# A change to a kernel

A Trainium2 kernel in raw Bass. Each change is traced through the code before it is run; then its result is given, and at the end why.

## The inputs

From the reference program:

~~~python
kernel_name = 'mk_hybrid_d4_jaxref_r8_f7e7f6'
~~~

The reference program's inputs, by name, type and shape:

~~~text
L0_attn_a_x: float32 [8, 256, 128]
L0_attn_a_ln1_w: float32 [6, 128]
L0_attn_a_ln1_b: float32 [6, 128]
L0_attn_a_wq: float32 [6, 128, 128]
L0_attn_a_wk: float32 [6, 128, 128]
L0_attn_a_wv: float32 [6, 128, 128]
L0_attn_a_wo: float32 [6, 128, 128]
L0_attn_a_bo: float32 [6, 128]
L0_attn_a_ln2_w: float32 [6, 128]
L0_attn_a_ln2_b: float32 [6, 128]
L0_attn_a_w1: float32 [6, 128, 512]
L0_attn_a_w2: float32 [6, 512, 128]
L0_attn_b_Wq: float32 [1, 128, 128]
L0_attn_b_Wk: float32 [1, 128, 128]
L0_attn_b_Wv: float32 [1, 128, 128]
L0_attn_b_Wg: float32 [128, 128]
L0_attn_b_Wo: float32 [128, 128]
L0_attn_b_gn_gamma: float32 [128]
L0_attn_b_gn_beta: float32 [128]
L0_ffn_wqkv: float32 [2, 128, 1536]
L0_ffn_q_scale: float32 [2, 64]
L0_ffn_k_scale: float32 [2, 64]
L0_ffn_wo: float32 [2, 512, 128]
L0_ffn_ln_g: float32 [2, 128]
L0_ffn_ln_b: float32 [2, 128]
L0_ffn_w1: float32 [2, 128, 682]
L0_ffn_b1: float32 [2, 682]
L0_ffn_w2: float32 [2, 341, 128]
L0_ffn_b2: float32 [2, 128]
L1_attn_a_ln1_g: float32 [128]
L1_attn_a_ln1_b: float32 [128]
L1_attn_a_ln2_g: float32 [128]
L1_attn_a_ln2_b: float32 [128]
L1_attn_a_rms_in_w: float32 [128]
L1_attn_a_Wq: float32 [128, 128]
L1_attn_a_Wk: float32 [128, 128]
L1_attn_a_Wv: float32 [128, 256]
L1_attn_a_conv_q_w: float32 [128, 4]
L1_attn_a_conv_k_w: float32 [128, 4]
L1_attn_a_conv_v_w: float32 [256, 4]
L1_attn_a_Wa: float32 [128, 4]
L1_attn_a_dt_bias: float32 [4]
L1_attn_a_A_log: float32 [4]
L1_attn_a_Wb: float32 [128, 4]
L1_attn_a_Wg: float32 [128, 256]
L1_attn_a_o_norm_w: float32 [64]
L1_attn_a_Wo: float32 [256, 128]
L1_attn_a_W2: float32 [128, 128]
L1_attn_a_b2: float32 [128]
L1_attn_b_w: float32 [128, 512]
L1_attn_b_u: float32 [128, 512]
L1_attn_b_bias: float32 [512]
L1_ffn_W: float32 [128, 128]
L1_ffn_b: float32 [128]
L1_ffn_lora_down: float32 [4, 100]
L1_ffn_lora_up: float32 [50, 4]
L1_ffn_down_aux: float32 [100, 128]
L1_ffn_up_aux: float32 [128, 50]
L2_attn_a_w_in: float32 [128, 256]
L2_attn_a_b_in: float32 [256]
L2_attn_a_w_gx: float32 [8, 32, 16]
L2_attn_a_b_gx: float32 [128]
L2_attn_a_w_ga: float32 [8, 32, 16]
L2_attn_a_b_ga: float32 [128]
L2_attn_a_a_real_param: float32 [128]
L2_attn_a_a_imag_param: float32 [128]
L2_attn_a_w_out: float32 [256, 128]
L2_attn_a_b_out: float32 [128]
L2_attn_b_W_qkv: float32 [384, 128]
L2_attn_b_b_qkv: float32 [384]
L2_ffn_W_r: float32 [128, 128]
L2_ffn_W_k: float32 [128, 128]
L2_ffn_W_v: float32 [128, 128]
L2_ffn_mu_r: float32 [128]
L2_ffn_mu_k: float32 [128]
L3_attn_a_in_proj_w: float32 [512, 128]
L3_attn_a_in_proj_b: float32 [512]
L3_attn_a_conv_w: float32 [256, 4]
L3_attn_a_conv_b: float32 [256]
L3_attn_a_A_log: float32 [16, 256]
L3_attn_a_D: float32 [256]
L3_attn_a_x_proj_w: float32 [96, 256]
L3_attn_a_dt_proj_w: float32 [256, 64]
L3_attn_a_dt_proj_b: float32 [256]
L3_attn_a_out_proj_w: float32 [128, 256]
L3_attn_a_out_proj_b: float32 [128]
L3_attn_b_W_q: float32 [128, 128]
L3_attn_b_W_k: float32 [128, 128]
L3_attn_b_W_v: float32 [128, 128]
L3_attn_b_W_o: float32 [128, 128]
L3_ffn_Wc: float32 [128, 32, 4]
L3_ffn_bc: float32 [32, 4]
L3_ffn_W1: float32 [32, 4, 128, 32]
L3_ffn_b1: float32 [32, 4, 32]
L3_ffn_W2: float32 [32, 4, 128, 32]
L3_ffn_b2: float32 [32, 4, 128]
~~~

## The kernel

This version passes the check below. Parts that the changes do not touch are left out, as marked.

~~~python
from contextlib import ExitStack
import numpy as np
import concourse.bass as bass
from concourse import mybir
F32 = mybir.dt.float32
ALU = mybir.AluOpType
ACT = mybir.ActivationFunctionType
AX = mybir.AxisListType.X
P = 128
SEQS = 8
LEN = 256
TOK = SEQS * LEN
# ... lines 13 to 16 left out
LN_EPS = 1e-5
# ... lines 18 to 26 left out
    def sb(self, name, shape):
        return self.stack.enter_context(self.nc.sbuf_tensor(f"{self.name}_{name}", shape, F32))
# ... lines 29 to 36 left out
class LayerNorm:
    def __init__(self, K, st, prefix, affine=False):
        self.K, self.affine = K, affine
# ... lines 40 to 44 left out
        nc, K = self.K.nc, self.K
# ... lines 46 to 69 left out
    def dve(self, dve, k, src, out, weight=None, bias=None):
# ... lines 71 to 75 left out
        for j in range(NJ):
# ... lines 77 to 80 left out
            if self.affine:
                dve.wait_ge(self.scaled, at(k, j))
                nc.vector.tensor_scalar(out[:, toks(j)], self.xc[:, toks(j)], weight, bias, ALU.mult, ALU.add)\
                    .then_inc(self.norm_ready, 1)
def _log1p_series(degree=5):
    top = 1.0 / 9
    nodes = top / 2 * (1 + np.cos(np.pi * (np.arange(degree + 1) + 0.5) / (degree + 1)))
# ... lines 88 to 90 left out
PI_IN = float(np.nextafter(np.float32(np.pi), np.float32(0)))
class Attention:
    def __init__(self, K, st, groups, heads, dv, scale, prefix="att_", sim_banks=lambda g: 2 * (g % 2),
                 moved_banks=4, o_bank=lambda g: 6 + g % 2):
        self.K, self.groups, self.G, self.dv, self.scale = K, groups, heads, dv, scale
# ... lines 96 to 132 left out
    def exps(self, act, base, g):
        act.wait_ge(self.max_ready, base + (g + 1))
        n = self.groups[g][1] * P
        for h in range(self.G):
            a = self.K.nc.scalar.activation(self.s[:, g % 3, h, 0:n], self.s[:, g % 3, h, 0:n], ACT.Exp,
                                            bias=self.stat[:, g % 4, 0, h:h + 1],
                                            accum_out=self.stat[:, g % 4, 1, h:h + 1])
        a.then_inc(self.p_ready, 1)
    def copy(self, act, base, g):
# ... lines 142 to 145 left out
        self.K.nc.scalar.activation(self.pt[:, g % 2, 0:m.shape[1]], m, ACT.Copy).then_inc(self.pt_copied, 1)
# ... lines 147 to 197 left out
def linear_attention_stage(K, depth=6):
    nc = K.nc
    HD, HEADS, CH = 16, 8, 4
    st = Stage(nc, "linattn")
# ... lines 202 to 205 left out
     st.x_done) = st.signals(
# ... lines 207 to 233 left out
    with nc.Block() as block:
# ... lines 235 to 316 left out
        def _(act):
            nc.scalar.preload_act_table_set("natural_log_exp_and_others")
            outer.act(act, 0)
            with act.Fori(0, depth) as l:
                inner.act(act, 2 * l)
                for j in range(NJ):
                    act.wait_ge(st.k_max, at(l, j))
                    for s in range(SPW):
                        a = nc.scalar.activation(ke[:, toks(SPW * j + s, LEN)], K.ps[:, 4 + j, toks(s, LEN)], ACT.Exp,
                                                 bias=kst[:, j, 0, s:s + 1], accum_out=kst[:, j, 1, s:s + 1])
# ... lines 327 to 329 left out
                for j in range(NJ):
                    act.wait_ge(st.v_ready, at(l, j))
                    nc.scalar.activation(vt[:, toks(j)], K.ps[:, j, :], ACT.Copy).then_inc(st.v_copied, 1)
                for j in range(NJ):
                    act.wait_ge(st.q_moved, at(l, j))
                    nc.scalar.activation(qt[:, toks(j)], K.ps[:, j, :], ACT.Copy).then_inc(st.q_copied, 1)
# ... lines 336 to 343 left out
                for c in range(CH):
                    for j in range(NJ):
                        act.wait_ge(st.hid_ready, at(CH * l + c, j))
                        nc.scalar.activation(leak[:, toks(j)], K.ps[:, j, :], ACT.Copy, scale=0.01)\
                            .then_inc(st.hid_leak, 1)
        @block.vector
        def _(dve):
            outer.dve(dve, 0, K.x, y)
            dve.wait_ge(outer.norm_ready, NJ)
            dve.sem_inc(st.y_ready, NJ)
            with dve.Fori(0, depth) as l:
                dve.wait_ge(st.wa_ready, 16 * l + 16)
                inner.dve(dve, 2 * l, y, h, ln1w, ln1b)
                for j in range(NJ):
# ... lines 358 to 361 left out
                    nc.vector.tensor_tensor(grouped(qs[:, toks(j)]), grouped(K.ps[:, j, :]),
                                            qst[:, j, 0:heads].unsqueeze(2).to_broadcast([P, heads, HD]),
                                            ALU.subtract).then_inc(st.q_shift, 1)
# ... lines 365 to 411 left out
def window_attention_stage(K, tag):
# ... lines 413 to 418 left out
    st = Stage(nc, f"window{tag}")
# ... lines 420 to 422 left out
     st.sh2_low, st.sh2_high, st.hid_a, st.hid_g, st.gelu_done, st.hid_done, st.mlp_ready, st.x_done) = st.signals(
# ... lines 424 to 460 left out
    hn = K.ln_xc
    gl, hid = qk[:, 0:3, :], [qk[:, 3:6, :], qk[:, 6:9, :]]
    seqs = lambda ap: ap.rearrange("p (s n) -> p s n", n=LEN)
# ... lines 464 to 487 left out
    with nc.Block() as block:
# ... lines 489 to 502 left out
        def _(pe):
            outer.pe(pe, 0, K.x, lambda j: None)
            with pe.Fori(0, DEPTH) as l:
                base, pair = l * att.n, lambda n: l * NJ + n
                def lin(n, i):
                    k = pair(n)
                    if i == 0:
                        pe.wait_ge(st.sh_low, k + 1)
                        pe.wait_ge(st.sh_high, k + 1)
                    if i >= depth(n):
                        pe.wait_ge(st.lin_read, k * 8 + (i + 1 - depth(n)))
                        pe.wait_ge(st.rot_read, k * 8 + (i + 1 - depth(n)))
                    for a in range(2):
                        mm = nc.tensor.matmul(K.ps[:, lin_bank(n, i) + a, :], wqk[i][a], sh[:, :],
                                              start=True, stop=True)
                    mm.then_inc(st.lin_ready, 1)
# ... lines 519 to 543 left out
                for i in range(2 * QC):
                    lin(0, i)
# ... lines 546 to 552 left out
                    v(0, t)
                pe.wait_ge(st.v_copied, pair(0) * TPW + TPW)
                pe.wait_ge(st.qk_done, pair(0) * 8 + 8)
                att.scores(pe, base, 0)
# ... lines 557 to 567 stand in the diff
                        att.values(pe, base, g)
                    norm(n + 1, GP - 1)
                    pe.wait_ge(st.lin_read, pair(n + 1) * 8 + 8)
                    pe.wait_ge(st.rot_read, pair(n + 1) * 8 + 8)
# ... lines 572 to 620 left out
        def _(act):
            nc.scalar.preload_act_table_set("natural_log_exp_and_others")
            outer.act(act, 0)
            with act.Fori(0, DEPTH) as l:
                nc.scalar.preload_act_table_set("natural_log_exp_and_others")
                base, pair = l * att.n, lambda n: l * NJ + n
                def shift_low(n):
                    act.wait_ge(st.y_ready, pair(n) + 1)
                    nc.scalar.activation(sh[0:64, :], tokens(y[0:64], n), ACT.Copy).then_inc(st.sh_low, 1)
                def shift2_low(n):
                    act.wait_ge(st.y_attn, pair(n) + 1)
                    nc.scalar.activation(tokens(sh2[0:64], n), tokens(ya[0:64], n), ACT.Copy).then_inc(st.sh2_low, 1)
                def square(n, i):
                    act.wait_ge(st.lin_ready, pair(n) * 8 + (i + 1))
                    if i >= NB:
                        act.wait_ge(st.qk_done, pair(n) * 8 + (i + 1 - NB))
                    nc.scalar.activation(sq[:, i % NB, :], K.ps[:, lin_bank(n, i), :], ACT.Square)\
                        .then_inc(st.sq_ready, 1)
                def inverse(n, i):
# ... lines 640 to 643 left out
                    nc.scalar.activation(r, r, ACT.Exp, scale=-0.5, bias=K.ln_shift).then_inc(st.rn_ready, 1)
                def copy_v(n, t):
                    act.wait_ge(st.v_ready, pair(n) * TPW + (t + 1))
                    nc.scalar.activation(vt[:, t, :], K.ps[:, v_bank(n, t), :], ACT.Copy).then_inc(st.v_copied, 1)
                def copy_output(n):
                    for c in range(QC):
                        act.wait_ge(st.o_turned, pair(n) * QC + (c + 1))
                        nc.scalar.activation(of[:, c, :], K.ps[:, c, :], ACT.Copy).then_inc(st.o_moved, 1)
                shift_low(0)
                for i in range(2 * QC + LAG):
                    if i < 2 * QC:
                        square(0, i)
                    if i >= LAG:
                        inverse(0, i - LAG)
                for t in range(TPW):
                    copy_v(0, t)
                shift_low(1)
# ... lines 661 to 668 stand in the diff
                            att.exps(act, base, GP * n + i + 1)
                    inverse(n + 1, GP - 2)
                    copy_v(n + 1, 0)
                    copy_v(n + 1, 1)
# ... lines 673 to 689 left out
                for j in range(NJ):
                    for c, (a, m) in enumerate(HC):
# ... lines 692 to 694 left out
                        nc.scalar.activation(gl[0:m, c, :], K.ps[0:m, c, :], ACT.Gelu, bias=b1g[c])\
# ... lines 696 to 715 left out
        def _(dve):
            outer.dve(dve, 0, K.x, y)
            dve.wait_ge(outer.norm_ready, NJ)
            dve.sem_inc(st.y_ready, NJ)
            dve.wait_ge(st.edge, 1)
            dve.wait_ge(st.tabs_ready, 16)
            with dve.Fori(0, DEPTH) as l:
# ... lines 723 to 735 left out
                def rotate(n, i):
                    k, b, kind = pair(n), lin_bank(n, i), 2 * (i // QC)
                    table = lambda a: tab[:, kind + a, :].unsqueeze(1).to_broadcast([P, SPW, LEN])
                    dve.wait_ge(st.tab_ready, l + 1)
                    dve.wait_ge(st.lin_ready, k * 8 + (i + 1))
                    if i >= NB:
                        dve.wait_ge(st.qk_done, k * 8 + (i + 1 - NB))
                    nc.vector.tensor_tensor(seqs(part[:, i % NB, 1, :]), seqs(K.ps[:, b + 1, :]), table(1),
                                            ALU.mult).then_inc(st.rot_read, 1)
                    dve.wait_ge(st.sq_ready, k * 8 + (i + 1))
                    nc.vector.tensor_tensor(seqs(part[:, i % NB, 0, :]), seqs(K.ps[:, b, :]), table(0),
                                            ALU.mult).then_inc(st.lin_read, 1)
# ... lines 748 to 761 left out
                for i in range(2 * QC + 1):
                    if i < 2 * QC:
                        rotate(0, i)
                    if i >= 1:
                        guard(0, i - 1)
                shift_high(1)
# ... lines 768 to 776 stand in the diff
                    guard(n + 1, GP - 1)
                    if n + 2 < NJ:
                        shift_high(n + 2)
                    att.mask_and_max(dve, base, GP * (n + 1))
# ... lines 781 to 809 left out
def window_attention_first(K):
    window_attention_stage(K, 0)
def window_attention_second(K):
    window_attention_stage(K, 1)
def retention_stage(K):
    nc = K.nc
    st = Stage(nc, "retention")
# ... lines 817 to 819 left out
     st.out_ready, st.x_done) = st.signals(
# ... lines 821 to 832 left out
    with nc.Block() as block:
# ... lines 834 to 876 left out
        def _(act):
            nc.scalar.preload_act_table_set("natural_log_exp_and_others")
            outer.act(act, 0)
            for j in range(NJ):
                act.wait_ge(st.v_ready, j + 1)
                nc.scalar.activation(vt[:, toks(j)], K.ps[:, 4 + j, :], ACT.Copy).then_inc(st.v_copied, 1)
            for j in range(NJ):
                act.wait_ge(st.q_ready, j + 1)
                nc.scalar.activation(qf[:, toks(j)], K.ps[:, j, :], ACT.Copy).then_inc(st.q_copied, 1)
# ... lines 886 to 889 left out
            nc.scalar.activation(co[:, 0, :], mv[:, :, 1], ACT.Ln, bias=K.eps_gn).then_inc(st.gn_log, 1)
# ... lines 891 to 893 left out
            for s in range(SEQS):
                act.wait_ge(st.gate_done, s // SPW + 1)
                seq = toks(s, LEN)
                nc.scalar.activation(ret[:, seq], ret[:, seq], ACT.Identity, scale=co[:, 1, s:s + 1],
                                     bias=co[:, 2, s:s + 1]).then_inc(st.gn_done, 1)
        @block.vector
        def _(dve):
# ... lines 901 to 911 left out
            for j in range(NJ):
                dve.wait_ge(st.ret_ready, j + 1)
                seqs = lambda ap: ap.rearrange("p (s n) -> p s n", n=LEN)
                nc.vector.tensor_tensor(seqs(ret[:, toks(j)]), seqs(K.ps[:, j, :]),
# ... lines 916 to 940 left out
def gated_delta_stage(K):
    nc = K.nc
    H, KD, VD, CC, PAD = 4, 32, 64, 2, 3
# ... lines 944 to 946 left out
    st = Stage(nc, "delta")
# ... lines 948 to 958 left out
     st.w2_ready, st.gelu, st.x_sum, st.x_done) = st.signals(
# ... lines 960 to 981 left out
    upto, after = ct[:, 0:P], ct[:, P:2 * P]
# ... lines 983 to 995 left out
    rep_b, rep_g = K.ln_xc, K.ln_sq
# ... lines 997 to 1005 left out
    seqs = lambda ap: ap.rearrange("p (s n) -> p s n", n=LEN)
# ... lines 1007 to 1011 left out
    with nc.Block() as block:
# ... lines 1013 to 1017 left out
        def _(pe):
            outer.pe(pe, 0, K.x, lambda j: None)
            inner.pe(pe, 0, y, lambda j: pe.wait_ge(outer.norm_ready, at(0, j)))
            for j in range(NJ):
                pe.wait_ge(st.rms_sq, j + 1)
                nc.tensor.matmul(K.ps[:, j, :], K.mean_mat, K.ln_sq[:, toks(j)], start=True, stop=True)\
# ... lines 1024 to 1040 left out
            for i in range(2):
                for j in range(NJ):
# ... lines 1043 to 1045 left out
                    nc.tensor.matmul(K.ps[:, j, :], head32, (K.ln_xc, K.ln_sq)[i][:, toks(j)], start=True, stop=True)\
# ... lines 1047 to 1153 left out
            for c in range(CC):
                for j in range(NJ):
                    pe.wait_ge(st.on_sq, at(c, j))
                    nc.tensor.matmul(K.ps[:, 4 * c + j, :], K.half_ones, (K.ln_xc, K.ln_sq)[c][:, toks(j)],
# ... lines 1158 to 1174 left out
        def _(act):
# ... lines 1176 to 1179 left out
            for j in range(NJ):
                act.wait_ge(inner.norm_ready, at(0, j))
                nc.scalar.activation(K.ln_sq[:, toks(j)], h[:, toks(j)], ACT.Square).then_inc(st.rms_sq, 1)
            for j in range(NJ):
                act.wait_ge(st.rms_ready, j + 1)
                nc.scalar.activation(K.ln_sq[:, toks(j)], K.ps[:, j, :], ACT.Ln, bias=K.eps_rms).then_inc(st.rms_log, 1)
            for j in range(NJ):
                act.wait_ge(st.rms_log, j + 1)
                nc.scalar.activation(K.ln_sq[:, toks(j)], K.ln_sq[:, toks(j)], ACT.Exp, scale=-0.5)\
# ... lines 1189 to 1191 left out
            for i in range(4):
                for j in range(NJ):
# ... lines 1194 to 1196 left out
                    nc.scalar.activation(xi[i % 2][:, SPW * j:SPW * (j + 1), PAD:],
                                         seqs(K.ps[:, 4 * ((i + 1) % 2) + j, :]), ACT.Copy).then_inc(st.x_in, 1)
# ... lines 1199 to 1204 left out
            for i in range(2):
                for j in range(NJ):
                    act.wait_ge(st.silu_done, i + 1)
                    nc.scalar.activation((K.ln_xc, K.ln_sq)[i][:, toks(j)], cv[i][:, toks(j)], ACT.Square)\
                        .then_inc(st.l2_sq, 1)
            for i in range(2):
                for j in range(NJ):
                    act.wait_ge(st.l2_ready, at(i, j))
                    nc.scalar.activation((K.ln_xc, K.ln_sq)[i][:, toks(j)], K.ps[:, j, :], ACT.Ln, bias=K.eps_rms)\
                        .then_inc(st.l2_log, 1)
            for i in range(2):
                for j in range(NJ):
                    act.wait_ge(st.l2_log, at(i, j))
                    r = (K.ln_xc, K.ln_sq)[i][:, toks(j)]
# ... lines 1219 to 1230 left out
            with act.Fori(0, SEQS) as b:
                seq = bass.ds(b * LEN, LEN)
                nc.scalar.activation(ks[:, :], kf[:, seq], ACT.Copy)
                nc.scalar.activation(kbs[:, :], kb[:, seq], ACT.Copy)
                nc.scalar.activation(qs[:, :], qf[:, seq], ACT.Copy)
                nc.scalar.activation(kts[:, :], k_tm[:, bass.ds(b * 2, 1), :].rearrange("p a n -> p (a n)"), ACT.Copy)\
# ... lines 1237 to 1240 left out
                for lv in range(1, LEVELS):
                    for u in range(2):
                        act.wait_ge(st.y_ready, b * (2 * LEVELS) + (2 * lv + u + 1))
                        nc.scalar.activation(ym[:, u], bank4(K.ps[:, u, :]), ACT.Copy).then_inc(st.y_copied, 1)
                for u in range(2):
                    act.wait_ge(st.d_ready, b * 2 + (u + 1))
                    nc.scalar.activation(dl[:, u, :], K.ps[:, (6, 1)[u], 0:H * VD], ACT.Copy).then_inc(st.d_copied, 1)
# ... lines 1248 to 1257 left out
            for c in range(CC):
                for j in range(NJ):
                    act.wait_ge(st.on_ready, at(c, j))
                    nc.scalar.activation((K.ln_xc, K.ln_sq)[c][:, toks(j)], K.ps[:, 4 * c + j, :], ACT.Ln,
                                         scale=1.0 / VD, bias=K.eps_rms).then_inc(st.on_log, 1)
# ... lines 1263 to 1274 left out
            for j in range(NJ):
                act.wait_ge(st.w2_ready, j + 1)
                nc.scalar.activation(kf[:, toks(j)], K.ps[:, j, :], ACT.Gelu, bias=b2).then_inc(st.gelu, 1)
# ... lines 1278 to 1301 left out
        def _(dve):
# ... lines 1303 to 1386 left out
            with dve.Fori(0, SEQS) as b:
# ... lines 1388 to 1396 left out
                for u in range(2):
                    dve.wait_ge(st.bm_done, b * (2 * LEVELS) + (u + 1))
                    nc.vector.tensor_tensor(xt[:, u], heads(K.ident), bm[:, 0, u], ALU.subtract).then_inc(st.xt_new, 1)
# ... lines 1400 to 1422 left out
                nc.vector.tensor_tensor(rr[:, :], v_tm[:, bass.ds(b * 2 + 1, 1), :].rearrange("p a v -> p (a v)"),
                                        ksd[:, :], ALU.subtract).then_inc(st.r_done, 1)
# ... lines 1425 to 1449 left out
def lora_linear_stage(K, tag):
    nc = K.nc
    st = Stage(nc, f"lora{tag}")
    (st.w_ready, st.t1_ready, st.t1_copied, st.t2_ready, st.t2_copied, st.delta_ready,
     st.weff_ready, st.out_ready, st.x_done) = st.signals(
# ... lines 1455 to 1457 left out
    w_t, down_t, down_aux, up_t, upaux_t, bias = (
# ... lines 1459 to 1462 left out
    with nc.Block() as block:
# ... lines 1464 to 1486 left out
        def _(dve):
# ... lines 1488 to 1495 left out
            for j in range(NJ):
                dve.wait_ge(st.out_ready, j + 1)
                nc.vector.scalar_tensor_tensor(K.x[:, toks(j)], K.ps[:, j, :], bias, K.x[:, toks(j)],
                                               ALU.add, ALU.add).then_inc(st.x_done, 1)
    st.end()
def lora_linear_first(K):
    lora_linear_stage(K, 0)
def lora_linear_second(K):
    lora_linear_stage(K, 1)
def lstm_stage(K):
    nc = K.nc
    st = Stage(nc, "lstm")
    (st.w_ready, st.gates_ready, st.gates_done, st.tanh_done, st.c_part, st.c_new, st.c_tanh,
     st.h_ready) = st.signals(
# ... lines 1510 to 1514 left out
    bias = [wt[:, 1024 + g:1025 + g] for g in range(4)]
# ... lines 1516 to 1519 left out
    hs = st.sb("hs", [P, SEQS, LEN])
    with nc.Block() as block:
# ... lines 1522 to 1525 left out
        def _(pe):
            pe.wait_ge(st.w_ready, 16)
            outer.pe(pe, 0, K.x, lambda j: None)
            for s in range(SEQS):
# ... lines 1530 to 1539 left out
                if s > 0:
                    pe.wait_ge(st.h_ready, s)
                    for g in range(4):
                        nc.tensor.matmul(K.ps[:, 4 * (s % 2) + g, 0:LEN], u[g], hs[:, s - 1, :],
                                         start=False, stop=True).then_inc(st.gates_ready, 1)
        @block.scalar
        def _(act):
# ... lines 1547 to 1549 left out
            for s in range(SEQS):
                for g, f in ((0, ACT.Sigmoid), (1, ACT.Sigmoid), (2, ACT.Sigmoid), (3, ACT.Tanh)):
# ... lines 1552 to 1554 left out
                    nc.scalar.activation(gate[:, g, :], K.ps[:, 4 * (s % 2) + g, 0:LEN], f, bias=bias[g])\
# ... lines 1556 to 1559 left out
        def _(dve):
            outer.dve(dve, 0, K.x, K.h)
            for s in range(SEQS):
# ... lines 1563 to 1572 left out
                nc.vector.tensor_tensor(hs[:, s, :], gate[:, 2, :], tc[:, :], ALU.mult).then_inc(st.h_ready, 1)
            dve.wait_ge(st.h_ready, SEQS)
            nc.vector.tensor_tensor(K.x[:, :], K.x[:, :], hs[:, :, :].rearrange("p s n -> p (s n)"), ALU.add)
    st.end()
TWO_PI_HI = float(np.float32(6.28125))
TWO_PI_LO = float(np.float32(2 * np.pi - 6.28125))
ROUND = float(1.5 * 2 ** 23)
def lru_stage(K):
    nc = K.nc
    st = Stage(nc, "lru")
    (st.w_ready, st.sp_e, st.sp_d, st.sp_r, st.sp_s, st.sp_z, st.sp_h, st.decay_col, st.xh_ready,
# ... lines 1584 to 1586 left out
     st.rot_d, st.rotated, st.scanned, st.out_ready, st.x_done, st.hrot_done) = st.signals(
        "w_ready sp_e sp_d sp_r sp_s sp_z sp_h decay_col xh_ready xh_done gate_ready gate_done xg "
        "logr_done r_done e2 om norm_log norm_done masked theta phi turn0 turn1 turn2 turn3 half "
        "sin_done cos_sq cos_done xn rot_a rot_b rot_c rot_d rotated scanned out_ready x_done "
# ... lines 1591 to 1611 left out
    ta, tb = K.ln_xc, K.ln_sq
    with nc.Block() as block:
# ... lines 1614 to 1639 left out
        def _(act):
# ... lines 1641 to 1645 left out
            for j in range(NJ):
                for c in range(2):
                    act.wait_ge(st.xh_ready, 2 * j + c + 1)
                    nc.scalar.activation(xh[:, c, toks(j)], K.ps[:, 4 * c + j, :], ACT.Identity, bias=b_in[c])\
                        .then_inc(st.xh_done, 1)
            for j in range(NJ):
                for g in range(2):
                    act.wait_ge(st.gate_ready, 2 * j + g + 1)
                    nc.scalar.activation((gx, ga)[g][:, toks(j)], K.ps[:, 4 * g + j, :], ACT.Sigmoid, bias=b_gate[g])\
# ... lines 1655 to 1669 left out
        def _(dve):
# ... lines 1671 to 1699 left out
            for s in range(SEQS):
                nc.vector.tensor_tensor_scan(ph[:, toks(s, LEN)], K.one.to_broadcast([P, LEN]),
                                             tn[:, toks(s, LEN)], 0.0, ALU.mult, ALU.add).then_inc(st.phi, 1)
            dve.wait_ge(st.phi, SEQS)
            nc.vector.tensor_scalar(tn[:, :], ph[:, :], 1.0 / (2 * np.pi), ROUND, ALU.mult, ALU.add)\
                .then_inc(st.turn0, 1)
            dve.wait_ge(st.turn0, 1)
            nc.vector.tensor_scalar(tn[:, :], tn[:, :], ROUND, None, ALU.subtract).then_inc(st.turn1, 1)
# ... lines 1708 to 1739 left out
            nc.vector.tensor_tensor(gx[:, :], gx[:, :], tn[:, :], ALU.subtract).then_inc(st.rotated, 1)
            dve.wait_ge(st.rotated, 2)
            dve.wait_ge(st.masked, 1)
            nc.vector.tensor_tensor_scan(ta[:, :], r[:, :], nrm[:, :], 0.0, ALU.mult, ALU.add).then_inc(st.scanned, 1)
            nc.vector.tensor_tensor_scan(tb[:, :], r[:, :], gx[:, :], 0.0, ALU.mult, ALU.add).then_inc(st.scanned, 1)
            dve.wait_ge(st.scanned, 2)
# ... lines 1746 to 1750 left out
            nc.vector.tensor_tensor(xh[:, 0, :], nrm[:, :], gx[:, :], ALU.subtract).then_inc(st.hrot_done, 1)
# ... lines 1752 to 1758 left out
def channel_mix_stage(K, tag):
    nc = K.nc
    st = Stage(nc, f"chmix{tag}")
    (st.w_ready, st.omm_ready, st.prev_ready, st.prev_edge, st.mixed, st.r_ready, st.r_gate,
     st.k_ready, st.k_relu, st.k_sq, st.v_ready, st.out_gated, st.x_done) = st.signals(
# ... lines 1764 to 1775 left out
    with nc.Block() as block:
# ... lines 1777 to 1793 left out
        def _(act):
# ... lines 1795 to 1797 left out
            for j in range(NJ):
                for i in range(2):
                    act.wait_ge(outer.norm_ready, at(0, j))
                    seqs = h[:, toks(j)].rearrange("p (s n) -> p s n", n=LEN)
                    dst = prev[:, i, toks(j)].rearrange("p (s n) -> p s n", n=LEN)
                    act.wait_ge(st.prev_edge, 1)
                    nc.scalar.activation(dst[:, :, 1:LEN], seqs[:, :, 0:LEN - 1], ACT.Copy, scale=omm[:, i:i + 1])\
# ... lines 1805 to 1838 left out
def channel_mix_first(K):
    channel_mix_stage(K, 0)
def channel_mix_second(K):
    channel_mix_stage(K, 1)
def causal_attention_stage(K):
    nc = K.nc
    st = Stage(nc, "causal")
    (st.w_ready, st.qk_ready, st.qk_done, st.v_ready, st.v_copied, st.o_turned, st.x_done) = st.signals(
        "w_ready qk_ready qk_done v_ready v_copied o_turned x_done")
# ... lines 1848 to 1850 left out
    bias = [wt[:, 384 + i:385 + i] for i in range(3)]
# ... lines 1852 to 1863 left out
    with nc.Block() as block:
# ... lines 1865 to 1891 left out
        def _(act):
# ... lines 1893 to 1895 left out
            for i in range(2):
                for j in range(NJ):
                    act.wait_ge(st.qk_ready, at(i, j))
                    nc.scalar.activation(qk[:, i, toks(j)], K.ps[:, 4 * i + j, :], ACT.Identity, bias=bias[i])\
                        .then_inc(st.qk_done, 1)
            for j in range(NJ):
                act.wait_ge(st.v_ready, j + 1)
                nc.scalar.activation(vt[:, toks(j)], K.ps[:, j, :], ACT.Copy).then_inc(st.v_copied, 1)
            att.act(act, 0)
        @block.vector
        def _(dve):
# ... lines 1907 to 1909 left out
            for j in range(NJ):
                dve.wait_ge(st.o_turned, j + 1)
                nc.vector.scalar_tensor_tensor(K.x[:, toks(j)], K.ps[:, j, :], bias[2], K.x[:, toks(j)],
                                               ALU.add, ALU.add).then_inc(st.x_done, 1)
    st.end()
def mamba_stage(K):
    nc = K.nc
    NS, DTR, CC, PAD = 16, 64, 2, 3
    st = Stage(nc, "mamba")
# ... lines 1919 to 1929 stand in the diff
    o = 0
    win = [wt[:, toks(i, P)] for i in range(4)]
    o += 512
    wx = [wt[:, o + 96 * c:o + 96 * (c + 1)] for c in range(CC)]
# ... lines 1934 to 1938 left out
    a_log = wt[:, o:o + CC * NS]
    o += CC * NS
# ... lines 1941 to 1949 left out
    ab = st.sb("ab", [P, CC, TOK])
    bx = st.sb("bx", [P, CC, TOK])
    yy = st.sb("yy", [P, CC, TOK])
    a2 = st.sb("a2", [P, 3, CC, NS])
# ... lines 1954 to 1960 stand in the diff
        @block.sync
        def _(sp):
            sp.dma_start(wt[:, :], K.d["mamba_w"]).then_inc(st.w_ready, 16)
        @block.tensor
        def _(pe):
# ... lines 1966 to 1993 left out
            with pe.Fori(0, NS // 2) as m:
                for u in range(2):
                    k = m * 2 + u
                    pe.wait_ge(st.picked, k + 1)
                    for i in range(2):
                        pe.wait_ge((st.b_used, st.c_used)[i], k * CC + CC)
# ... lines 2000 to 2002 left out
                        mm.then_inc(st.bc_ready, 1)
            for j in range(NJ):
                pe.wait_ge(st.y_gated, CC)
                for c in range(CC):
                    mm = nc.tensor.matmul(K.ps[:, j, :], wo[c], yy[:, c, toks(j)], start=(c == 0), stop=(c == 1))
                mm.then_inc(st.out_ready, 1)
        @block.scalar
        def _(act):
# ... lines 2011 to 2015 left out
            for j in range(NJ):
                for c in range(CC):
                    act.wait_ge(st.in_ready, 4 * j + 3 + c)
                    nc.scalar.activation(z[c][:, toks(j)], K.ps[:, 4 * (j % 2) + 2 + c, :], ACT.Silu,
                                         bias=in_b[2 + c]).then_inc(st.z_done, 1)
# ... lines 2021 to 2023 left out
            for j in range(NJ):
                act.wait_ge(st.xdbl_ready, j + 1)
                nc.scalar.activation(xd[:, toks(j)], K.ps[0:96, j, :], ACT.Copy).then_inc(st.xdbl_copied, 1)
            for j in range(NJ):
                for c in range(CC):
                    act.wait_ge(st.dt_ready, 2 * j + c + 1)
                    nc.scalar.activation(dt[:, c, toks(j)], K.ps[:, 4 + (2 * j + c) % 4, :], ACT.Identity,
                                         bias=dt_b[c]).then_inc(st.dt_biased, 1)
            nc.scalar.preload_act_table_set("natural_log_exp_and_others")
            act.wait_ge(st.dt_biased, 2 * NJ)
            for c in range(CC):
                nc.scalar.activation(ab[:, c, :], dt[:, c, :], ACT.Abs).then_inc(st.dt_abs, 1)
                act.wait_ge(st.dt_abs, c + 1)
                nc.scalar.activation(ab[:, c, :], ab[:, c, :], ACT.Exp, scale=-1.0).then_inc(st.dt_exp, 1)
            for c in range(CC):
                act.wait_ge(st.sp_rest, c + 1)
                nc.scalar.activation(bx[:, c, :], bx[:, c, :], ACT.Ln).then_inc(st.sp_log, 1)
            act.wait_ge(st.dt_done, CC)
            with act.Fori(0, NS // 2) as m:
                for u in range(2):
                    k = m * 2 + u
                    for c in range(CC):
                        act.wait_ge(st.picked, k + 1)
# ... lines 2047 to 2052 stand in the diff
            pool.wait_ge(st.a_inv, 1)
            pool.wait_ge(st.dt_done, CC)
            pool.wait_ge(st.zeroed, 1)
            def pick(k, u):
                for i in range(2):
                    nc.gpsimd.tensor_copy(selb[:, u, i, :],
# ... lines 2059 to 2077 stand in the diff
            dve.wait_ge(st.w_ready, 16)
            dve.wait_ge(st.a_exp, 1)
            nc.vector.tensor_scalar(flat(a2[:, 0]), flat(a2[:, 0]), -1.0, None, ALU.mult).then_inc(st.a_neg, 1)
            dve.wait_ge(st.a_neg, 1)
# ... lines 2082 to 2087 left out
            nc.vector.tensor_tensor(flat(a2[:, 2]), flat(a2[:, 2]), flat(a2[:, 1]), ALU.add).then_inc(st.a_safe, 1)
            dve.wait_ge(st.a_safe, 1)
            nc.vector.reciprocal(flat(a2[:, 2]), flat(a2[:, 2])).then_inc(st.a_inv, 1)
            dve.wait_ge(outer.norm_ready, NJ)
            for j in range(NJ):
                for c in range(CC):
                    dve.wait_ge(st.in_ready, 4 * j + c + 1)
                    nc.vector.tensor_scalar(xi[:, c, SPW * j:SPW * (j + 1), PAD:], seqs(K.ps[:, 4 * (j % 2) + c, :]),
# ... lines 2096 to 2098 left out
            for c in range(CC):
                nc.vector.tensor_scalar(seqs(xc[:, c, :]), xi[:, c, :, 3:3 + LEN], conv_w[c][3], conv_b[c],
                                        ALU.mult, ALU.add).then_inc(st.conv, 1)
            for k in (2, 1, 0):
                for c in range(CC):
                    dve.wait_ge(st.conv, 2 * (3 - k) + c - 1)
                    v = nc.vector.scalar_tensor_tensor(seqs(xc[:, c, :]), xi[:, c, :, k:k + LEN], conv_w[c][k],
                                                       seqs(xc[:, c, :]), ALU.mult, ALU.add)
                    v.then_inc(st.conved if k == 0 else st.conv, 1)
            for c in range(CC):
                dve.wait_ge(st.dt_exp, c + 1)
                nc.vector.tensor_scalar(bx[:, c, :], ab[:, c, :], 1.0, None, ALU.add).then_inc(st.sp_w, 1)
                dve.wait_ge(st.sp_w, c + 1)
                nc.vector.scalar_tensor_tensor(ab[:, c, :], bx[:, c, :], 1.0, ab[:, c, :],
                                               ALU.subtract, ALU.subtract).then_inc(st.sp_rest, 1)
            for c in range(CC):
                dve.wait_ge(st.sp_rest, c + 1)
                nc.vector.scalar_tensor_tensor(dt[:, c, :], dt[:, c, :], 0.0, ab[:, c, :],
                                               ALU.max, ALU.subtract).then_inc(st.sp_most, 1)
            for c in range(CC):
                dve.wait_ge(st.sp_most, c + 1)
                dve.wait_ge(st.sp_log, c + 1)
                nc.vector.tensor_tensor(dt[:, c, :], dt[:, c, :], bx[:, c, :], ALU.add).then_inc(st.dt_done, 1)
            dve.wait_ge(st.dt_done, CC)
            for c in range(CC):
                nc.vector.tensor_scalar(yy[:, c, :], xc[:, c, :], d_skip[c], None, ALU.mult).then_inc(st.scanned, 1)
            dve.wait_ge(st.scanned, CC)
# ... lines 2126 to 2160 stand in the diff
                dve.wait_ge(st.out_ready, j + 1)
                nc.vector.scalar_tensor_tensor(K.x[:, toks(j)], K.ps[:, j, :], out_b, K.x[:, toks(j)],
                                               ALU.add, ALU.add).then_inc(st.x_done, 1)
    st.end()
def rope_attention_stage(K):
# ... lines 2166 to 2168 left out
    st = Stage(nc, "rope")
    (st.w_ready, st.lin_ready, st.rot_cos, st.rot_sin, st.rotated, st.v_ready, st.v_copied,
     st.q_copied, st.q_head, st.o_turned, st.o_moved, st.proj_ready, st.x_done, st.heads_read,
     st.first_kv) = st.signals(
# ... lines 2173 to 2198 left out
    with nc.Block() as block:
# ... lines 2200 to 2235 left out
        def _(act):
            nc.scalar.preload_act_table_set("natural_log_exp_and_others")
            outer.act(act, 0)
            for j in range(NJ):
                act.wait_ge(st.v_ready, j + 1)
                nc.scalar.activation(vt[:, toks(j)], K.ps[:, 4 + j, :], ACT.Copy).then_inc(st.v_copied, 1)
            act.wait_ge(st.rotated, 2 * NJ)
            act.wait_ge(st.v_copied, NJ)
            nc.scalar.activation(kst[:, :, :].rearrange("p s n -> p (s n)"), qk[:, 1, 0:2 * LEN], ACT.Copy)
            nc.scalar.activation(vst[:, :, :].rearrange("p s n -> p (s n)"), vt[:, 0:2 * LEN], ACT.Copy)\
# ... lines 2246 to 2248 left out
            for j in range(NJ):
                act.wait_ge(st.o_turned, j + 1)
                nc.scalar.activation(ot[:, toks(j)], K.ps[:, j, :], ACT.Copy).then_inc(st.o_moved, 1)
# ... lines 2252 to 2279 left out
        def _(dve):
            outer.dve(dve, 0, K.x, K.h)
            dve.wait_ge(st.w_ready, 16)
            for i in range(2):
                for j in range(NJ):
                    b = (NJ * i + j) % 2
                    n = NJ * i + j
                    seqs = lambda ap: ap.rearrange("p (s n) -> p s n", n=LEN)
# ... lines 2288 to 2291 left out
                    nc.vector.tensor_tensor(seqs(part[:, 0, :]), seqs(K.ps[:, 2 * b, :]), both(cos), ALU.mult)\
                        .then_inc(st.rot_cos, 1)
                    nc.vector.tensor_tensor(seqs(part[:, 1, :]), seqs(K.ps[:, 2 * b + 1, :]), both(sin), ALU.mult)\
# ... lines 2295 to 2310 left out
def switch_stage(K, tag):
# ... lines 2312 to 2317 left out
    st = Stage(nc, f"switch{tag}")
    (st.w_ready, st.w2_ready, st.logit_ready, st.biased, st.logits, st.maxima, st.chosen,
     st.chosen_tm, st.chosen_copied, st.x_tm, st.x_copied, st.picked, st.picked_copied,
     st.h1_ready, st.h1_biased, st.h1_done, st.h2_ready, st.h2_copied, st.turned, st.result_ready,
     st.y_ready, st.x_done) = st.signals(
        "w_ready w2_ready logit_ready biased logits maxima chosen chosen_tm chosen_copied x_tm "
        "x_copied picked picked_copied h1_ready h1_biased h1_done h2_ready h2_copied turned "
# ... lines 2325 to 2334 left out
    perm_tm = K.ln_xc
    h_tm = K.ln_sq
# ... lines 2337 to 2340 left out
    with nc.Block() as block:
        scalar_copy, vector_copy = nc.scalar.activation, nc.vector.tensor_copy
        def picked_copy(copy, eng, n):
            eng.wait_ge(st.picked, n + 1)
# ... lines 2345 to 2349 left out
            args = (ACT.Copy,) if copy is scalar_copy else ()
            copy(dst, src, *args).then_inc(st.picked_copied, 1)
        def result_copy(copy, eng, n):
# ... lines 2353 to 2355 left out
            args = (ACT.Copy,) if copy is scalar_copy else ()
# ... lines 2357 to 2365 left out
        def _(pe):
# ... lines 2367 to 2380 left out
            for j in range(NJ):
# ... lines 2382 to 2385 left out
                for t in range(TPW):
                    for g in range(4):
# ... lines 2388 to 2390 left out
                        if t == TPW - 1:
                            mm.then_inc(st.picked, 1)
# ... lines 2393 to 2426 left out
        def _(act):
# ... lines 2428 to 2430 left out
            for j in range(NJ):
                act.wait_ge(st.logit_ready, j + 1)
                nc.scalar.activation(logit[:, toks(j)], K.ps[:, j, :], ACT.Identity, bias=bc).then_inc(st.biased, 1)
            act.wait_ge(outer.norm_ready, NJ)
            for j in range(NJ):
                act.wait_ge(st.x_tm, j + 1)
                nc.scalar.activation(h_tm[:, toks(j)], K.ps[:, 4 + j, :], ACT.Copy).then_inc(st.x_copied, 1)
# ... lines 2438 to 2483 left out
def switch_first(K):
    switch_stage(K, 0)
def switch_second(K):
# ... lines 2487 to 2489 left out
def build(nc, d, out):
    K = Kernel()
    K.nc, K.d = nc, d
    stored = nc.alloc_semaphore("output_stored")
    with ExitStack() as ctx:
        def sb(name, shape):
            return ctx.enter_context(nc.sbuf_tensor(name, shape, F32))
        K.ps = ctx.enter_context(nc.psum_tensor("ps", [P, 8, W], F32))
        K.x = sb("x", [P, TOK])
        K.y = sb("y", [P, TOK])
        K.h = sb("h", [P, TOK])
        K.ln_xc = sb("ln_xc", [P, TOK])
        K.ln_sq = sb("ln_sq", [P, TOK])
        consts = sb("consts", [P, d["consts"].shape[1]])
        K.mean_mat = consts[:, 0:128]
        K.ident = consts[:, 128:256]
        K.head_mask16 = consts[:, 256:384]
        K.half_ones = consts[:, 384:512]
        K.causal = consts[:, 512:1024]
        K.banded = consts[:, 1024:1536]
        K.gamma_row = consts[:, 1536:1792]
        K.gamma_col = consts[:, 1792:1794]
        K.eps_ln = consts[:, 1794:1795]
# ... lines 2513 to 2520 stand in the diff
        with nc.Block() as block:
            tm = K.y
            @block.sync
            def _(sp):
                sp.dma_start(consts[:, :], d["consts"]).then_inc(st.loaded, 16)
# ... lines 2526 to 2540 left out
        for stage in STAGES:
            stage(K)
        st = Stage(nc, "store")
        (st.moved, st.copied) = st.signals(
            "moved copied")
        with nc.Block() as block:
# ... lines 2547 to 2558 left out
            @block.sync
            def _(sp):
                for j in range(NJ):
                    sp.wait_ge(st.copied, j + 1)
                    sp.dma_start(out.rearrange("b (t p) f -> p (b t) f", p=P)[:, TPW * j:TPW * (j + 1), :],
                                 tm[:, toks(j)].rearrange("p (t f) -> p t f", f=P)).then_inc(stored, 16)
                sp.wait_ge(stored, 16 * NJ)
        st.end()
STAGES = [
    linear_attention_stage,
    window_attention_first,
    retention_stage,
    window_attention_second,
    gated_delta_stage,
    lora_linear_first,
    lstm_stage,
    lora_linear_second,
    lru_stage,
    channel_mix_first,
    causal_attention_stage,
    channel_mix_second,
    mamba_stage,
    switch_first,
    rope_attention_stage,
    switch_second,
]
def _constants():
    ar = np.arange(P)
    cols = [
        np.full((P, P), 1.0 / P),
        np.eye(P),
        (ar[:, None] // 16 == ar[None, :] // 16),
        (ar[:, None] // 64 == ar[None, :] // 64),
# ... lines 2592 to 2594 left out
        cols.append(np.where(key[None, :] <= (ar + P * t)[:, None], 0.0, -1e30))
    for t in range(2):
        back = (ar + P * t)[:, None] - key[None, :]
        cols.append(np.where((back >= 0) & (back <= 64), 0.0, -1e30))
# ... lines 2599 to 2605 stand in the diff
    return np.concatenate([v.reshape(-1, P).T for v in vectors], 1)
def _chunks(w):
    return np.concatenate(list(w.reshape(-1, P, w.shape[1])), 1)
def _block_diagonal(blocks):
# ... lines 2610 to 2644 left out
def _arrays(v):
    a = {"consts": _constants(), "x": v["L0_attn_a_x"].reshape(TOK, P)}
# ... lines 2647 to 2695 left out
    a["lstm_w"] = np.concatenate([g("w"), g("u"), _columns(g("bias"))], 1)
# ... lines 2697 to 2732 left out
~~~

## The check

Each version is built for the chip and then run in the instruction-level simulator with its race detector on. The run must end, and the outputs must be finite and agree with the reference within bounds. A version can fail by a data race, a semaphore race, a deadlock, NaN or inf, wrong values, a read of memory that it has not written, or a refusal by the build. The simulator fills memory that was never written with NaN and refuses most reads of bytes that still belong to an earlier tile.

## Change 1, to the kernel above

~~~diff
--- before.py
+++ after.py
@@ -557,11 +557,11 @@
                 for n in range(NJ - 1):
                     for i in range(GP):
                         g = GP * n + i
+                        lin(n + 1, i)
                         if i < GP - 1:
                             pe.wait_ge(att.masked, base + (g + 1))
                             att.scores(pe, base, g + 1)
                         att.turn(pe, base, g)
-                        lin(n + 1, i)
                         if i >= 1:
                             norm(n + 1, i - 1)
                             pe.wait_ge(att.o_copied, base + g)
@@ -661,8 +661,8 @@
                 att.exps(act, base, 0)
                 for n in range(NJ - 1):
                     for i in range(GP):
+                        square(n + 1, i)
                         att.copy(act, base, GP * n + i)
-                        square(n + 1, i)
                         if i >= LAG:
                             inverse(n + 1, i - LAG)
                         if i < GP - 1:
@@ -768,9 +768,9 @@
                 att.mask_and_max(dve, base, 0)
                 for n in range(NJ - 1):
                     for i in range(GP):
+                        rotate(n + 1, i)
                         if i < GP - 1:
                             att.mask_and_max(dve, base, GP * n + i + 1)
-                        rotate(n + 1, i)
                         if i >= 1:
                             guard(n + 1, i - 1)
                         att.output(dve, base, GP * n + i)
@@ -1919,11 +1919,11 @@
     (st.w_ready, st.in_ready, st.x_in, st.edge, st.z_done, st.conv, st.conved, st.silu_done,
      st.xdbl_ready, st.xdbl_copied, st.dt_ready, st.dt_biased, st.dt_abs, st.dt_exp, st.sp_w,
      st.sp_rest, st.sp_most, st.sp_log, st.dt_done, st.a_exp, st.a_neg, st.a_tiny, st.a_keep,
-     st.a_safe, st.a_inv, st.picked, st.bc_ready, st.abar_done, st.bx_done, st.b_used, st.cut,
+     st.a_safe, st.a_inv, st.picked, st.bc_ready, st.abar_done, st.less_one, st.bx_done, st.bx1_done, st.b_used, st.cut,
      st.scanned, st.c_used, st.summed, st.y_d, st.y_gated, st.out_ready, st.x_done, st.zeroed) = st.signals(
         "w_ready in_ready x_in edge z_done conv conved silu_done xdbl_ready xdbl_copied dt_ready "
         "dt_biased dt_abs dt_exp sp_w sp_rest sp_most sp_log dt_done a_exp a_neg a_tiny a_keep a_safe "
-        "a_inv picked bc_ready abar_done bx_done b_used cut scanned c_used summed y_d y_gated "
+        "a_inv picked bc_ready abar_done less_one bx_done bx1_done b_used cut scanned c_used summed y_d y_gated "
         "out_ready x_done zeroed")
     outer = LayerNorm(K, st, "outer_")
     wt = st.sb("wt", [P, K.d["mamba_w"].shape[1]])
@@ -1954,7 +1954,8 @@
     acol = st.sb("acol", [P, 2, 2, CC])
     selb = st.sb("selb", [96, 2, 2, P])
     z = [K.y, st.sb("z1", [P, TOK])]
-    hs = [K.ln_xc, K.ln_sq]
+    ab1 = st.sb("ab1", [P, TOK])
+    hs = [[K.ln_xc, K.ln_sq], [K.h, st.sb("h1", [P, TOK])]]
     flat = lambda ap: ap.rearrange("p c n -> p (c n)")
     seqs = lambda ap: ap.rearrange("p (s n) -> p s n", n=LEN)
     with nc.Block() as block:
@@ -2047,6 +2048,9 @@
                         act.wait_ge(st.scanned, k * CC + c + 1)
                         nc.scalar.activation(ab[:, c, :], dt[:, c, :], ACT.Exp, scale=acol[:, u, 0, c:c + 1])\
                             .then_inc(st.abar_done, 1)
+                    act.wait_ge(st.abar_done, k * CC + CC)
+                    act.wait_ge(st.bx1_done, k + 1)
+                    nc.scalar.activation(ab1[:, :], ab[:, 1, :], ACT.Copy, bias=-1.0).then_inc(st.less_one, 1)
         @block.gpsimd
         def _(pool):
             nc.gpsimd.memset(xi[:, :, :, 0:PAD], 0.0).then_inc(st.edge, 1)
@@ -2059,19 +2063,29 @@
                                           K.ident[0:96, bass.ds(k + (DTR + NS * i), 1)].to_broadcast([96, P]))
                     p = nc.gpsimd.tensor_copy(acol[:, u, i, :].unsqueeze(2), a2[:, 2 * i, :, bass.ds(k, 1)])
                 p.then_inc(st.picked, 1)
-            def add_to_y(k):
+            def grow(k):
+                pool.wait_ge(st.less_one, k + 1)
+                pool.wait_ge(st.b_used, k * CC + (CC + 1))
+                nc.gpsimd.tensor_tensor(bx[:, 1, :], bx[:, 1, :], ab1[:, :], ALU.mult).then_inc(st.bx1_done, 1)
+            def add_to_y(k, u):
                 for c in range(CC):
                     pool.wait_ge(st.c_used, k * CC + CC + (c + 1))
-                    nc.gpsimd.tensor_tensor(yy[:, c, :], yy[:, c, :], hs[c][:, :], ALU.add).then_inc(st.summed, 1)
+                    pool.wait_ge(st.summed, k * CC + CC + (c + 1))
+                    nc.gpsimd.tensor_tensor(yy[:, c, :], yy[:, c, :], hs[u][c][:, :], ALU.add).then_inc(st.summed, 1)
+            pool.sem_inc(st.bx1_done, 1)
             pick(0, 0)
+            pick(1, 1)
+            grow(0)
             with pool.Fori(0, NS // 2 - 1) as m:
-                pick(m * 2 + 1, 1)
-                add_to_y(m * 2)
-                pick(m * 2 + 2, 0)
-                add_to_y(m * 2 + 1)
-            pick(NS - 1, 1)
-            add_to_y(NS - 2)
-            add_to_y(NS - 1)
+                for u in range(2):
+                    k = m * 2 + (u + 1)
+                    pool.wait_ge(st.c_used, k * CC + CC)
+                    pick(k + 1, u)
+                    grow(k)
+                    add_to_y(m * 2 + u, u)
+            grow(NS - 1)
+            add_to_y(NS - 2, 0)
+            add_to_y(NS - 1, 1)
         @block.vector
         def _(dve):
             outer.dve(dve, 0, K.x, K.h)
@@ -2126,35 +2140,38 @@
             dve.sem_inc(st.zeroed, 1)
             dve.sem_inc(st.b_used, CC)
             dve.sem_inc(st.c_used, CC)
-            dve.sem_inc(st.summed, CC)
+            dve.sem_inc(st.summed, 2 * CC)
             with dve.Fori(0, NS // 2) as m:
                 for u in range(2):
                     k = m * 2 + u
-                    for c in range(CC):
+                    for c in (1, 0):
                         dve.wait_ge(st.bc_ready, k * 2 + 1)
                         dve.wait_ge(st.picked, k + 1)
                         nc.vector.scalar_tensor_tensor(bx[:, c, :], K.ps[:, 0:4, :].rearrange("p b n -> p (b n)"),
                                                        acol[:, u, 1, c:c + 1], xc[:, c, :], ALU.mult, ALU.mult)\
                             .then_inc(st.b_used, 1)
+                    dve.wait_ge(st.b_used, k * CC + 2 * CC)
+                    dve.wait_ge(st.abar_done, k * CC + 1)
+                    nc.vector.scalar_tensor_tensor(bx[:, 0, :], ab[:, 0, :], 1.0, bx[:, 0, :],
+                                                   ALU.subtract, ALU.mult).then_inc(st.bx_done, 1)
+                    dve.wait_ge(st.bx_done, k + 1)
+                    nc.vector.memset(seqs(ab[:, 0, :])[:, :, 0:1], 0.0).then_inc(st.cut, 1)
+                    dve.wait_ge(st.less_one, k + 1)
+                    nc.vector.memset(seqs(ab[:, 1, :])[:, :, 0:1], 0.0).then_inc(st.cut, 1)
                     for c in range(CC):
-                        dve.wait_ge(st.b_used, k * CC + CC + (c + 1))
-                        dve.wait_ge(st.abar_done, k * CC + (c + 1))
-                        nc.vector.scalar_tensor_tensor(bx[:, c, :], ab[:, c, :], 1.0, bx[:, c, :],
-                                                       ALU.subtract, ALU.mult).then_inc(st.bx_done, 1)
-                        dve.wait_ge(st.bx_done, k * CC + (c + 1))
-                        nc.vector.memset(seqs(ab[:, c, :])[:, :, 0:1], 0.0).then_inc(st.cut, 1)
-                    for c in range(CC):
+                        h = hs[u][c]
                         dve.wait_ge(st.cut, k * CC + (c + 1))
                         dve.wait_ge(st.summed, k * CC + (c + 1))
-                        nc.vector.tensor_tensor_scan(hs[c][:, :], ab[:, c, :], bx[:, c, :], 0.0, ALU.mult, ALU.add)\
+                        if c == 1:
+                            dve.wait_ge(st.bx1_done, k + 2)
+                        nc.vector.tensor_tensor_scan(h[:, :], ab[:, c, :], bx[:, c, :], 0.0, ALU.mult, ALU.add)\
                             .then_inc(st.scanned, 1)
-                    for c in range(CC):
                         dve.wait_ge(st.bc_ready, k * 2 + 2)
                         dve.wait_ge(st.scanned, k * CC + CC + (c + 1))
-                        nc.vector.tensor_tensor(hs[c][:, :], hs[c][:, :], K.ps[:, 4:8, :].rearrange("p b n -> p (b n)"),
+                        nc.vector.tensor_tensor(h[:, :], h[:, :], K.ps[:, 4:8, :].rearrange("p b n -> p (b n)"),
                                                 ALU.mult).then_inc(st.c_used, 1)
             for c in range(CC):
-                dve.wait_ge(st.summed, CC * NS + CC)
+                dve.wait_ge(st.summed, CC * NS + 2 * CC)
                 dve.wait_ge(st.z_done, CC * NJ)
                 nc.vector.tensor_tensor(yy[:, c, :], yy[:, c, :], z[c][:, :], ALU.mult).then_inc(st.y_gated, 1)
             for j in range(NJ):
@@ -2513,8 +2530,7 @@
         K.eps_gn = consts[:, 1795:1796]
         K.eps_rms = consts[:, 1796:1797]
         K.ln_shift = consts[:, 1797:1798]
-        K.half_pi = consts[:, 1798:1799]
-        K.one = consts[:, 1799:1800]
+        K.one = consts[:, 1798:1799]
         st = Stage(nc, "load")
         (st.loaded, st.moved, st.copied) = st.signals(
             "loaded moved copied")
@@ -2599,7 +2615,7 @@
     gamma = 1.0 - 2.0 ** -5.0
     cols.append(np.broadcast_to(gamma ** np.arange(LEN, dtype=np.float64), (P, LEN)))
     cols.append(np.stack([gamma ** -(ar + P * t).astype(np.float64) for t in range(2)], 1))
-    for v in (LN_EPS, 1e-3, 1e-6, 10 * np.log(2.0), np.pi / 2, 1.0):
+    for v in (LN_EPS, 1e-3, 1e-6, 10 * np.log(2.0), 1.0):
         cols.append(np.full((P, 1), v))
     return np.ascontiguousarray(np.concatenate(cols, 1).astype(np.float32))
 def _columns(*vectors):
~~~

### Trace

1. Hunks in diff order.
 - Window PE: `lin(n + 1, i)` moves ahead of `att.scores(g+1)` and `att.turn(g)`. It touches the `lin_bank` pair, `sh` and `lin_ready`.
 - Window ACT: `square(n + 1, i)` moves ahead of `att.copy`. It touches `sq` and `sq_ready`.
 - Window DVE: `rotate(n + 1, i)` moves ahead of `mask_and_max(g+1)`. It touches `part`, `rot_read` and `lin_read`.
 - Mamba signals: `less_one` and `bx1_done` are added to both the tuple and the string, at matching places.
 - Mamba buffers: `ab1` and `h1` (8 KiB each) are added, and `hs` becomes two pairs, the second using `K.h`.
 - Mamba ACT: a Copy with `bias=-1.0` goes from `ab[:,1]` to `ab1`.
 - Mamba Pool: `grow` is added, `pick` runs earlier, and `add_to_y` takes a slot.
 - Mamba DVE: c runs (1, 0), the c=1 product goes to Pool, and the initial value of `summed` becomes 4.
 - Constants: the `half_pi` column is dropped, so `one` sits at 1798.

2. Window, cycle through the new order? At step i (group g):
 - PE runs lin(i), scores(g+1), turn(g), norm(i-1), values(g).
 - ACT runs square(i), copy(g), inverse(i-LAG), exps(g+1).
 - DVE runs rotate(i), mask(g+1), guard(i-1), output(g).

 lin(i) waits for reads up to i-depth, which are rotates of earlier steps. At i=0 it waits on `sh_low` and `sh_high`; `shift_low(1)` and `shift_high(1)` are queued before the loops. square(i) needs lin(i), and rotate(i) needs both. None of the three now needs an attention item of the same step. scores(g+1) waits `masked` at g+1, meaning mask(g) of the previous DVE step. turn(g) needs exps(g), the tail of the previous ACT step, and copy(g) follows turn(g). The chain runs forward.

3. Does `guard` close a loop? The trailing `inverse(n + 1, GP - 2)` fits LAG = 2, so inverse(i-1) stands in ACT step i+1, after square(i+1) and copy(g+1). If guard(i-1) waits on it, DVE is held in step i after mask(g+1). PE needs lin(i+1), whose reads are rotates up to i and already done, then scores(g+2) with mask(g+1) done, then turn(g+1) with exps(g+1). All are available. values(g) in PE step i needs `o_copied` for output(g-1), an earlier DVE step. square against inverse and rotate against guard keep their relative order, so the `qk_done` waits see the same sequence. No cycle appears in the printed lines.

4. Do the lin banks lose an ordering that turn(g) supplied? turn(g) used to stand between earlier ACT work and lin. For n=0 the lines `pe.wait_ge(st.v_copied, pair(0) * TPW + TPW)` and `pe.wait_ge(st.qk_done, pair(0) * 8 + 8)` precede scores(0), so V copies and rotations are finished before lin(1, 0). For i >= depth the `lin_read` and `rot_read` waits guard the banks. `lin_bank`, the window's bank choices and the waits before lin(2, 0) are left out. This stays a residual risk.

5. Mamba ACT, k=0. The Exp writes wait `scanned` 1 and 2, met by the two `yy` instructions. The Copy waits `abar_done` 2 and `bx1_done` 1, given by `pool.sem_inc`. For k=1, c=0 waits `scanned` 3 (the c=0 scan of k=0) and c=1 waits 4. The Copy waits `bx1_done` 2, which is grow(0), so `ab1` is free. Last trip k=15 waits 16, which is grow(14). ScalarE takes scale and bias immediates by the Trainium skill's ScalarE page, so the operand form is legal there.

6. `grow(k)`. It waits `less_one` k+1 and `b_used` 2k+3. The initial `b_used` is 2 and DVE writes c=1 first, so 3 at k=0 means `bx[:, 1]` has landed. At k=15 the value is 33 = 2+30+1. The product (abar-1)·bx matches the removed `subtract, mult`. The c=1 scan waits `bx1_done` k+2, being 1 initial plus k+1 grows. The next DVE write of `bx[:, 1]` follows a wait on that scan through `scanned` 2k+4. All operands are in SBUF, so GpSimd may take them.

7. Cut of `ab`. `ab[:, 0]` is zeroed after `bx_done` k+1, so its reader is done. `ab[:, 1]` is zeroed after `less_one` k+1, so the Copy has read it. `cut` 2k+1 and 2k+2 match the c=0 and c=1 scans. The removed second product took its `abar_done` wait for c=1 with it; `less_one` replaces that, since the Copy itself waits `abar_done` 2k+2.

8. `hs` slots. Initial `summed` is 4. Scan k=0 waits 1, 2 and k=1 waits 3, 4, each slot's first use. k=2 waits 5, 6, which are add_to_y(0) on both halves. k=15 waits 31, 32, which need 28 adds, through k=13. `add_to_y(k)` waits `c_used` 2k+3 and 2k+4, then `summed` 2k+3+c: at k=0 this is 3, 4, met initially; at k=1, 5 is the earlier add into the same `yy[:, 0]`. The final wait is 36 = 4+32.

9. Is `K.h` still read when scan k=1 overwrites it? It holds the normalised input for PE's in-projection. DVE has waited `bc_ready` from later PE matmuls, and TensorE completes matmuls in program order. Its bytes are free.

10. Pool order and `pick`. The sequence is pick 0, pick 1, grow 0. At m=0, u=0, k=1: wait `c_used` 4 (k=0 finished), pick(2, 0), grow(1), add_to_y(0, 0). `c_used` 4 implies `bc_ready` 2, both `b_used` and, through `cut`, `less_one` 1, so every reader of `selb` and `acol` slot 0 is done. At m=6, u=1, k=14 the loop picks 15 into slot 1; after it come grow(15), add 14, add 15. There are sixteen picks and sixteen grows.

11. Deadlock in mamba? DVE's k=1 c=1 scan needs grow(1), which needs `less_one` 2; ACT needs `picked` 2, the c=0 and c=1 scans of k=0, and grow(0). Pool reaches grow(1) after `c_used` 4, from k=0. DVE k=2 needs pick(2), queued before grow(1), and add_to_y(0), after it. The order advances.

12. Semaphore mixes. Pool's plain increment of `bx1_done` must precede grow(0), because ACT's Copy needs value 1 before `less_one` rises. DVE's increment of `summed` precedes any `c_used` from products. Both are ordered.

13. Constants. From 1794 the columns are LN_EPS, 1e-3, 1e-6, 10 log 2 and 1.0, so 1798 is `one`. Use of `half_pi` is not visible; the lru signals `half` and `cos_sq` suggest a cosine formed without it.

14. Space. The large mamba buffers plus globals come to roughly 180 KiB with the 16 KiB added, against about 208 usable; some allocations are left out, so the total cannot be formed.

15. No fault follows from the printed lines. The riskiest new access is Pool's in-place product on `bx[:, 1]` between two DVE instructions, closed by `dve.wait_ge(st.bx1_done, k + 2)`. The left-out window bank map is the remaining doubt. The forecast is a pass.

Verdict before the run: it passes the check (chance of passing: 82 in 100).

### Result

The version passed the check.

## Why change 1 passed

A near version failed with a data race:

~~~text
RaceCondition: Single-core race (core 0)
READ(mamba_yy) without proper synchronization with prior op WRITE(mamba_yy) which is Pool instruction #21, but this READ is only synchronized with Pool instructions through #20.
Prior Instruction I-449 :  PL TensorTensor wait:S[mamba_c_used]>=R[Pool_tmp_446] out=[dt.float32@mamba_yy_set:[[4096, 128], [1, 2048]]] in=[dt.float32@mamba_yy_set:[[4096, 128], [1, 2048]], dt.float32@ln_xc_set:[[2048, 128], [1, 2048]]] op=AluOpType.add  update:S[mamba_summed]++1
[cut]
~~~

From that version to this one (the hunks that bear on the fault; 6 others are left out):

~~~diff
--- before.py
+++ after.py
@@ -2071,4 +2071,5 @@
                 for c in range(CC):
                     pool.wait_ge(st.c_used, k * CC + CC + (c + 1))
+                    pool.wait_ge(st.summed, k * CC + CC + (c + 1))
                     nc.gpsimd.tensor_tensor(yy[:, c, :], yy[:, c, :], hs[u][c][:, :], ALU.add).then_inc(st.summed, 1)
             pool.sem_inc(st.bx1_done, 1)
~~~

The place most easily broken is the in-place add into `yy[:, c, :]` in `add_to_y`. Before the change an indirect chain ordered it. `hs` had one slot per half and `summed` started at 2, so the k=1 c=0 scan waited 3, which is add 0 complete. The next add waited on `c_used`, which came after that scan.

With two slots `summed` starts at 4, so the k=1 scan's waits for 3 and 4 are met at the start. `c_used` then says nothing about the previous add.

The added line `pool.wait_ge(st.summed, k * CC + CC + (c + 1))` restores the order: at k=1 it waits 5 and 6, the two adds of k=0.

In the hunk shown, that line is all that the near version lacks; 6 other hunks are not printed. Its message names the prior write, I-449, the `yy` plus `ln_xc` add waiting on `mamba_c_used` alone, and a READ of `mamba_yy` synchronized only through #20 while the write is #21. The reader is cut; it is likely the next add into the same half, since the final DVE reader waits for all 36.

The rule is the message's: a read needs proper synchronization with the earlier Pool write, here a wait covering it. The Trainium skill's GPSIMD page says consecutive Pool instructions are no barrier between the Q7 cores, but its stale read is of partitions that a different core wrote, and successive adds here cover the same 128 partitions. The near version's effect on a chip: not run.

The trace in hindsight. The forecast was right. Step 8 decided it: its counts recount correctly (k=0 met by the initial 4, k=1 waits 5, k=15 scans need 28 adds, end 36), and it identifies 5 as the earlier add into the same half. It does not say that the second `hs` slot removed the old protection, and step 15 ranks `bx` as riskier.

Steps 2, 3, 4 and 9 rest partly on left-out waits, banks or readers, and the 180 KiB in step 14 is an estimate. The pass settles, for the build and simulator, the bank doubt of step 4, the space doubt and the unseen `half_pi` uses.

To carry over. When a buffer gains a second slot and its semaphore a larger initial count, check which other accesses were ordered only through the old one-slot wait, such as an in-place Pool accumulation, and find the wait that now orders them.
